# A change to a kernel

A Trainium2 kernel in raw Bass. Each change is traced through the code before it is run; then its result is given, and at the end why.

## The inputs

From the reference program:

~~~python
kernel_name = 'mk_gnn_preln_d2_gnn_r8_bb2b6b'
~~~

The reference program's inputs, by name, type and shape:

~~~text
x: float32 [6250, 128]
src: int32 [200000]
dst: int32 [200000]
edge_attr_64: float32 [200000, 64]
L0_gnn_W1: float32 [128, 64]
L0_gnn_b1: float32 [64]
L0_gnn_W2: float32 [64, 128]
L0_gnn_b2: float32 [128]
L1_gnn_We1: float32 [64, 128]
L1_gnn_be1: float32 [128]
L1_gnn_We2: float32 [128, 128]
L1_gnn_be2: float32 [128]
L1_gnn_Wlin: float32 [128, 128]
L1_gnn_Wn1: float32 [128, 128]
L1_gnn_bn1: float32 [128]
L1_gnn_Wn2: float32 [128, 128]
L1_gnn_bn2: float32 [128]
~~~

## The kernel

This version passes the check below. Parts that the changes do not touch are left out, as marked.

~~~python
import concourse.bass as bass
from concourse import mybir
from contextlib import ExitStack
fp32 = mybir.dt.float32
bf16 = mybir.dt.bfloat16
int32 = mybir.dt.int32
ALU = mybir.AluOpType
ACT = mybir.ActivationFunctionType
AX = mybir.AxisListType
P = 128
N_NODES, N_EDGES = 6250, 200000
F, HID, RBF = 128, 64, 64
NB = -(-N_NODES // P)
LAST_ROWS = N_NODES - (NB - 1) * P
W = 16
NW = NB * P // W
WB = P // W
WC = W * NB
CB = 7
CHUNKS = NB // CB
T = 2
UE = P * T
Q = 4
U = Q * T
GE = P * U
G = -(-N_EDGES // GE)
RING = 4
ITERS = G // RING
HALVES = -(-G // P)
FULL1 = N_EDGES // GE - P
TAIL = N_EDGES - (P + FULL1) * GE
G1 = G - P
UNITS = G * Q
NC = G * U
WP = NW // 4
FAR = 1024
EXACT = 256
PAD_DST = NB * P - 1
PARTS = 3
TW = PARTS * HID
EPS = 1e-5
# ... lines 42 to 44 left out
def gnn_kernel(nc, x, src, dst, edge_attr, W1, b1, W2, b2, We1, be1, We2, be2, Wlin, Wn1, bn1, Wn2, bn2, out):
    ctx = ExitStack()
    with ctx:
        def sb(name, shape, dt):
            return ctx.enter_context(nc.sbuf_tensor(name, shape, dt))
        def sem(name):
            return ctx.enter_context(nc.semaphore(name))
        gcn_table = [nc.dram_tensor(f"gcn_table{i}", (NB * P, TW), bf16, kind="Internal").ap() for i in range(2)]
        adjacency = nc.dram_tensor("adjacency", (NB, P, WB * WC), bf16, kind="Internal").ap()
        lin_table = nc.dram_tensor("lin_table", (NB * P, F), fp32, kind="Internal").ap()
        ident = sb("ident", [P, P], fp32)
        iota_f = sb("iota_f", [P, P], fp32)
        iota_u = sb("iota_u", [P, P, U], bf16)
        base_i = sb("base_i", [P, NB], int32)
        neg_base = sb("neg_base", [P, NB], fp32)
# ... lines 60 to 88 left out
        ADJ = 2 * WB * WC
        shared1 = sb("shared1", [P, 2 * ADJ // 4], fp32)
        shared2 = sb("shared2", [P, 2 * ADJ // 4], fp32)
        shared3 = sb("shared3", [P, 3 * NC], fp32)
        def part(mem, at, n, dt=fp32):
            v = mem[:, at:at + n]
            return v if dt is fp32 else v.bitcast(dt)
        def halves(v):
            return v.rearrange("p (k e) -> p k e", k=HALVES)
        RAW = HALVES * GE
        raw_d = halves(part(shared1, 0, RAW, int32))
        raw_s = halves(part(shared1, RAW, RAW, int32))
        raw_f = halves(part(shared1, 2 * RAW, RAW))
        dst_i = part(shared1, RAW, NC, int32)
        tmp_i = part(shared1, 0, NC, int32)
        pre = agg
        HOT = 2 * HALVES * Q * WP + UNITS + WC
        adj = [part(m, i * ADJ // 4, ADJ // 4, bf16) for m in (shared1, shared2) for i in range(2)]
        sq = part(shared2, 0, CB * F).rearrange("p (b f) -> p b f", f=F)
        dlo = part(shared2, CB * F, NC // 2, bf16)
        dhi = part(shared2, CB * F + NC // 2, NC // 2, bf16)
        idx_all = sb("idx_all", [P, NC], int32)
        dst_f = sb("dst_f", [P, NC], fp32)
        key = part(shared3, 0, NC)
        src_lo = part(shared3, NC, NC)
        key_b = part(shared3, 2 * NC, NC)
        um_i = sb("um_i", [P, 2, HALVES * Q], int32)
        um_f = sb("um_f", [P, 2, HALVES * Q], fp32)
        um_w = part(pre, 0, 2 * HALVES * Q * WP).rearrange("p (c w) -> p c w", w=WP)
        mm_i = sb("mm_i", [P, 2 * HALVES], int32)
        mm_f = sb("mm_f", [P, 2 * HALVES], fp32)
        unit_i = part(pre, 2 * HALVES * Q * WP, UNITS, int32)
        win_i = sb("win_i", [P, 4], int32)
        win_f = sb("win_f", [P, 4], fp32)
        win_lo = sb("win_lo", [P, 4], fp32)
        win_hi = sb("win_hi", [P, 4], fp32)
        win_t = sb("win_t", [P, 4], fp32)
        windows = sb("windows", [1, 2, NW], int32)
        iota_i = part(pre, HOT + P * U + NB * U, P, int32)
        col_i = part(pre, 2 * HALVES * Q * WP + UNITS, WC, int32)
        col_h = sb("col_h", [P, WC], mybir.dt.float16)
        iota_b = sb("iota_b", [P, P], bf16)
        blk_key = sb("blk_key", [P, NB], fp32)
        tile_lo = sb("tile_lo", [P, T, P], bf16)
        tile_col = sb("tile_col", [P, T, WC], bf16)
        counts = sb("counts", [P, NW], fp32)
        most = sb("most", [P, 1], fp32)
        over_f = sb("over_f", [1, 1], fp32)
        over_i = sb("over_i", [1, 1], int32)
        bounds = sb("bounds", [1, 2 * HALVES * P], int32)
        idx = sb("idx", [P, RING, U], int32)
        gat_w = part(shared2, 0, RING * U * F)
        gat = gat_w.rearrange("p (s u f) -> p s u f", s=RING, u=U)
        gat_b = gat_w.bitcast(bf16).rearrange("p (s c) -> p s c", s=RING)
        ea = part(shared2, RING * U * F, RING * U * RBF).rearrange("p (s c) -> p s c", s=RING)
        hch_in = part(shared2, CB * F, CB * HID).rearrange("p (b c) -> p b c", b=CB)
        hist_lo = part(pre, HOT, P * U, bf16).rearrange("p (s d u) -> p s d u", s=2, u=U)
        hist_hi = part(pre, HOT + P * U, NB * U, bf16).rearrange("p (s d u) -> p s d u", s=2, u=U)
        hot_b = part(shared3, 0, P * U // 2, bf16).rearrange("p (d u) -> p d u", u=U)
        dl_b = sb("dl_b", [P, U], bf16)
        dl_f = sb("dl_f", [P, U], fp32)
        hot_f = part(shared3, 0, U * P).rearrange("p (u d) -> p u d", u=U)
        ea_t = part(shared3, U * P, 4 * P)
        act_t = part(shared3, U * P + 4 * P, 8 * P).rearrange("p (h e) -> p h e", h=2)
        msg = part(shared3, U * P + 12 * P, 8 * F).rearrange("p (h i f) -> p h i f", h=2, i=4)
        c0 = sb("c0", [P, CB, F], fp32)
        c1 = sb("c1", [P, CB, F], fp32)
        hch = sb("hch", [P, CB, F], fp32)
        CHT = 3 * NC - CB * P
        assert CHT >= max(2 * NC, U * P + 12 * P + 8 * F)
        cht = part(shared3, CHT, CB * P).rearrange("p (b q) -> p b q", q=P)
        st = sb("st", [P, 4, CB], fp32)
        pa = ctx.enter_context(nc.psum_tensor("pa", [P, 2, 512], fp32))
        pb = ctx.enter_context(nc.psum_tensor("pb", [P, 2, 512], fp32))
        pc = ctx.enter_context(nc.psum_tensor("pc", [P, 512], fp32))
        pd = ctx.enter_context(nc.psum_tensor("pd", [P, 512], fp32))
        pa_f = pa[:, :, :].rearrange("p a b -> p (a b)")
        pb_f = pb[:, :, :].rearrange("p a b -> p (a b)")
        banks = [pa[:, 0, :], pa[:, 1, :], pb[:, 0, :], pb[:, 1, :]]
        deg_ps = pd[:, 0:NB]
        win_ps = [pa, pb]
# ... lines 170 to 178 left out
        act_done = sem("act_done")
        raw_fp = sem("raw_fp")
        turned = sem("turned")
        turned_out = sem("turned_out")
        mm_ready = sem("mm_ready")
        row_ready = sem("row_ready")
        bounds_ready = sem("bounds_ready")
        um_ready = sem("um_ready")
        um_rows = sem("um_rows")
        win_cols = sem("win_cols")
        win_rows = sem("win_rows")
        windows_ready = sem("windows_ready")
        tile_hot = [sem(f"tile_hot{t}") for t in range(T)]
        tile_used = [sem(f"tile_used{t}") for t in range(T)]
        win_ready = sem("win_ready")
        win_out = sem("win_out")
        adj_stored = [sem(f"adj_stored{i}") for i in range(2)]
        adj_loaded = [sem(f"adj_loaded{i}") for i in range(4)]
        sums_ready = [sem(f"sums_ready{i}") for i in range(2)]
        sums_out = [sem(f"sums_out{i}") for i in range(2)]
        most_ready = sem("most_ready")
        most_row = sem("most_row")
        over_ready = sem("over_ready")
        hist_hot = sem("hist_hot")
        hist_used = sem("hist_used")
        deg_ready = sem("deg_ready")
        class Node:
            def __init__(self, n):
                self.var = sem(f"{n}_var")
                self.std = sem(f"{n}_std")
                self.h = sem(f"{n}_h")
                self.turned = sem(f"{n}_turned")
                self.ht = sem(f"{n}_ht")
                self.mm = sem(f"{n}_mm")
                self.out = sem(f"{n}_out")
                self.stored = sem(f"{n}_stored")
        ln1, lin2, ln2 = Node("ln1"), Node("lin2"), Node("ln2")
# ... lines 216 to 220 left out
            def __init__(self, n):
                self.idx_ready = sem(f"{n}_idx_ready")
                self.gathered = [sem(f"{n}_gathered{s}") for s in range(RING)]
                self.rows_used = sem(f"{n}_rows_used")
                self.hot = sem(f"{n}_hot")
                self.summed = sem(f"{n}_summed")
                self.added = sem(f"{n}_added")
# ... lines 228 to 233 left out
        hid_mm = sem("hid_mm")
        hid_act = sem("hid_act")
        w_mm = sem("w_mm")
        msg_ready = sem("msg_ready")
        passed = sem("passed")
        shared_free = sem("shared_free")
        N_W = 17
        N_POOL = 11
        block = ctx.enter_context(nc.Block())
        def window_spans(eng, regs, b):
            for m in range(2):
                eng.load(regs[m * WB:(m + 1) * WB], windows[0:1, m, bass.ds(b * WB, WB)])
            return [(eng.snap(regs[w], min_val=0, max_val=UNITS - 1), eng.snap(regs[WB + w], min_val=1, max_val=UNITS))
                    for w in range(WB)]
        def first_block(eng, g):
            return eng.value_load(bounds[0:1, bass.ds(g, 1)], min_val=0, max_val=NB - 1)
        def end_block(eng, g):
            return eng.value_load(bounds[0:1, bass.ds(g + HALVES * P, 1)], min_val=1, max_val=NB)
        @block.sync
        def _(sp):
            sp.wait_ge(raw_set, 2)
            for raw, arr in ((raw_d, dst), (raw_s, src)):
                sp.dma_start(raw[:, 0, :], arr[0:P * GE].rearrange("(p e) -> p e", e=GE)).then_inc(raw_loaded, 16)
                sp.dma_start(raw[0:FULL1, 1, :],
                             arr[P * GE:(P + FULL1) * GE].rearrange("(p e) -> p e", e=GE)).then_inc(raw_loaded, 16)
# ... lines 259 to 263 left out
            def row(v, n):
                return v.rearrange("(a n) -> a n", a=1).to_broadcast([n, v.shape[0]])
# ... lines 266 to 272 left out
            for to, of in loads:
                sp.dma_start(to, of).then_inc(w_loaded, 16)
            def store_adj(b, i):
                sp.wait_ge(win_out, (b + 1) * WB + 2)
                sp.dma_start(adjacency[bass.ds(b, 1), :, :].rearrange("a p c -> p (a c)"), adj[i]).then_inc(adj_stored[i], 16)
            store_adj(0, 0)
            with sp.Fori(0, NB // 2) as it:
# ... lines 280 to 284 left out
            def store_table(i):
                sp.wait_ge(split_ready[i], CHUNKS)
                sp.dma_start(gcn_table[i].rearrange("(b p) c -> p b c", p=P), table_sb[:, :, :]).then_inc(table_stored[i], 16)
            with sp.If_ne(over, 0):
                store_table(0)
                store_table(1)
            with sp.Else():
                def load_adj(b, i):
                    sp.dma_start(adj[i], adjacency[bass.ds(b, 1), :, :].rearrange("a p c -> p (a c)")).then_inc(adj_loaded[i], 16)
                sp.wait_ge(adj_stored[0], 16 * (NB // 2 + 1))
                sp.wait_ge(adj_stored[1], 16 * (NB // 2))
# ... lines 296 to 306 left out
            with sp.Fori(0, CHUNKS) as c:
                sp.wait_ge(ln2.out, c + 1)
                sp.dma_start(rows[:, bass.ds(c * CB, CB), :], c1[:, :, :]).then_inc(ln2.stored, 16)
            def load_ea(g, s):
                rows = edge_attr[bass.ds(g * GE, GE), :].rearrange("(q p t) f -> p q (t f)", q=Q, t=T)
                sp.dma_start(ea[:, s, :].rearrange("p (q c) -> p q c", q=Q), rows).then_inc(ea_loaded[s], 16)
# ... lines 313 to 329 left out
            with sp.Fori(0, CHUNKS - 1) as c:
                sp.wait_ge(down.out, c + 1)
                sp.dma_start(out[bass.ds(c * (CB * P), CB * P), :].rearrange("(b p) f -> p b f", p=P),
                             c1[:, :, :]).then_inc(out_stored, 16)
            sp.wait_ge(down.out, CHUNKS)
            sp.dma_start(out[(NB - CB) * P:(NB - 1) * P, :].rearrange("(b p) f -> p b f", p=P),
                         c1[:, 0:CB - 1, :]).then_inc(out_stored, 16)
            sp.dma_start(out[(NB - 1) * P:N_NODES, :], c1[0:LAST_ROWS, CB - 1, :]).then_inc(out_stored, 16)
            sp.wait_ge(out_stored, 16 * (CHUNKS + 1))
        @block.gpsimd
        def _(pool):
            pool.memset(raw_d[:, 1, :], PAD_DST).then_inc(raw_set, 1)
            pool.iota(raw_s[:, 1, :], pattern=[[1, GE]], base=0, channel_multiplier=0).then_inc(raw_set, 1)
            pool.memset(xr[:, NB - 1, :], 0.0).then_inc(raw_set, 1)
            pool.iota(iota_i[:, :], pattern=[[1, P]], base=0, channel_multiplier=0).then_inc(pool_consts, 1)
            pool.iota(base_i[:, :], pattern=[[-P, NB]], base=0, channel_multiplier=0).then_inc(pool_consts, 1)
            pool.memset(ident[:, :], 0.0).then_inc(pool_consts, 1)
            pool.memset(ones3[:, :], 1.0).then_inc(pool_consts, 1)
            pool.memset(zeros_b[:, :], 0.0).then_inc(pool_consts, 1)
            pool.memset(eps_col[:, :], EPS).then_inc(pool_consts, 1)
            pool.iota(col_i[:, :], pattern=[[1, WC]], base=0, channel_multiplier=0).then_inc(pool_consts, 1)
            pool.iota(win_i[:, :], pattern=[[WP, 4]], base=0, channel_multiplier=1).then_inc(pool_consts, 1)
            pool.iota(unit_i[:, 0:Q * P], pattern=[[1, Q], [Q, P]], base=0, channel_multiplier=0).then_inc(pool_consts, 1)
            pool.iota(unit_i[:, Q * P:UNITS], pattern=[[1, Q], [Q, G1]], base=Q * P, channel_multiplier=0).then_inc(pool_consts, 1)
            pool.wait_ge(pool_consts, N_POOL - 1)
            pool.affine_select(out=ident[:, :], in_=ident[:, :], compare_op=ALU.not_equal, fill=1.0, base=0,
                               pattern=[[-1, P]], channel_multiplier=1).then_inc(pool_consts, 1)
            def gather(ps, table, dest, s):
                for j in range(U):
                    pool.indirect_dma_start(
                        out=dest(s, j), out_offset=None, in_=table,
                        in_offset=bass.IndirectOffsetOnAxis(ap=idx[:, s, j:j + 1], axis=0)).then_inc(ps.gathered[s], 16)
            def edge_pass(ps, table, dest):
                for s in range(RING):
                    pool.wait_ge(ps.idx_ready, s + 1)
                    gather(ps, table, dest, s)
                with pool.Fori(1, ITERS) as it:
                    for s in range(RING):
                        pool.wait_ge(ps.idx_ready, it * RING + (s + 1))
                        pool.wait_ge(ps.rows_used, it * RING + (s - RING + 1))
                        pool.sem_inc(passed, 1)
                        gather(ps, table, dest, s)
            pool.wait_ge(over_ready, 1)
            over = pool.alloc_register("over_pool")
            pool.load(over, over_i[0:1, 0:1])
            with pool.If_ne(over, 0):
                for i in range(2):
                    pool.wait_ge(table_stored[i], 16)
                    edge_pass(gcn[i], gcn_table[i], lambda s, j: gat_b[:, s, j * TW:(j + 1) * TW])
            pool.wait_ge(ln2.stored, 16 * CHUNKS)
            edge_pass(lin, lin_table, lambda s, j: gat[:, s, j, :])
        @block.scalar
        def _(act):
            mine = act.alloc_register("act_steps")
            act.reg_mov(mine, 0)
            def step(ins):
                ins.then_inc(act_done, 1)
                act.reg_add(mine, mine, 1)
                act.wait_ge(act_done, mine)
# ... lines 389 to 391 left out
            def transposes_out(nd, c, n):
                act.wait_ge(nd.turned, c + 1)
                act.wait_ge(nd.mm, c)
                act.activation(cht[0:n, :, :], pa_f[0:n, 0:CB * P].rearrange("p (b q) -> p b q", q=P),
                               ACT.Copy).then_inc(nd.ht, 1)
            def std(nd, c):
                act.wait_ge(nd.var, c + 1)
                act.activation(st[:, 2, :], st[:, 1, :], ACT.Sqrt, bias=eps_col[:, :], scale=1.0 / F).then_inc(nd.std, 1)
            act.wait_ge(pool_consts, N_POOL)
            with act.Fori(0, CHUNKS) as c:
                std(ln1, c)
                transposes_out(ln1, c, P)
                act.wait_ge(ln1.mm, c + 1)
                act.activation(tmsg[:, bass.ds(c * CB, CB), :],
                               pb[:, 0, 0:CB * HID].rearrange("p (b q) -> p b q", q=HID), ACT.Copy).then_inc(ln1.out, 1)
            act.wait_ge(deg_ready, 1)
            act.activation(deg_sb[:, :], deg_ps, ACT.Sqrt, bias=1.0).then_inc(deg_ready, 1)
            def next_idx(ps, g, s):
                act.activation(idx[:, s, :], idx_all[:, bass.ds(g * U, U)], ACT.Copy).then_inc(ps.idx_ready, 1)
            def first_idx(ps):
                for s in range(RING):
                    next_idx(ps, s, s)
            def after_gather(ps, it, s):
                act.wait_ge(ps.gathered[s], (it + 1) * (16 * U))
                next_idx(ps, (it + 1) * RING + s, s)
# ... lines 417 to 419 left out
            def sums_copy(i, b, bank):
                act.wait_ge(sums_ready[i], b + 1)
                act.activation(agg_gcn[:, bass.ds(b, 1), :].rearrange("p a c -> p (a c)"), bank[:, 0:TW],
                               ACT.Copy).then_inc(sums_out[i], 1)
            def build_block(b, i, stored, first=False):
                if not first:
                    act.wait_ge(adj_stored[i], stored)
                for w in range(WB):
                    n = b * WB + w
                    act.wait_ge(win_ready, n + 1)
                    act.activation(adj[i][:, w * WC:(w + 1) * WC].rearrange("p (h c) -> p h c", h=2),
                                   win_ps[w % 2][:, :, 0:WC // 2], ACT.Copy,
                                   accum_out=counts[:, bass.ds(n, 1)]).then_inc(win_out, 1)
                    if w == 1 and not first:
                        sums_copy(0, b - 1, sums[1 - i])
            act.wait_ge(shared_free, 1)
            build_block(0, 0, 0, first=True)
            with act.Fori(0, NB // 2) as it:
# ... lines 438 to 443 left out
            def gather_idx(i):
                first_idx(gcn[i])
                with act.Fori(0, ITERS - 1) as it:
                    for s in range(RING):
                        after_gather(gcn[i], it, s)
                for s in range(RING):
                    act.wait_ge(gcn[i].gathered[s], ITERS * 16 * U)
# ... lines 451 to 453 left out
            with act.Else():
                act.wait_ge(split_ready[1], CHUNKS)
                with act.Fori(0, NB // 4) as it:
                    for i in range(4):
# ... lines 458 to 467 left out
            def edge_act(g):
                act.wait_ge(ea_turned, g + 1)
                act.wait_ge(hid_mm, g)
                act.activation(ea_t[:, :], pd[:, :], ACT.Copy).then_inc(ea_out, 1)
                act.wait_ge(hid_mm, g + 1)
                act.wait_ge(w_mm, g)
                act.activation(act_t[:, :, :], pa[:, :, :], ACT.Silu, bias=be1_col[:, :]).then_inc(hid_act, 1)
# ... lines 475 to 489 left out
        def _(dve):
            mine = dve.alloc_register("dve_steps")
            dve.reg_mov(mine, 0)
            def step(ins):
                ins.then_inc(dve_done, 1)
                dve.reg_add(mine, mine, 1)
                dve.wait_ge(dve_done, mine)
            def bc(ap, n):
                return ap.rearrange("p (b a) -> p b a", a=1).to_broadcast([P, ap.shape[1], n])
            def lanes(t, g, n):
                return t[:, bass.ds(g * U, U)].rearrange("p (a u) -> p a u", a=1).to_broadcast([P, n, U])
            dve.wait_ge(pool_consts, N_POOL - 1)
            step(dve.tensor_copy(iota_f[:, :], iota_i[:, :]))
            step(dve.tensor_copy(iota_u[:, :, :], bc(iota_i[:, :], U)))
            step(dve.tensor_copy(neg_base[:, :], base_i[:, :]))
            step(dve.tensor_copy(iota_b[:, :], iota_i[:, :]))
            step(dve.tensor_copy(col_h[:, :], col_i[:, :]))
            step(dve.tensor_scalar(blk_key[:, :], neg_base[:, :], float(NB), None, ALU.mult))
            step(dve.tensor_copy(win_f[:, :], win_i[:, :]))
            dve.wait_ge(raw_loaded, 16 * 6)
            dve.tensor_copy(raw_f[:, :, :], raw_d[:, :, :]).then_inc(raw_fp, 1)
            by_unit = raw_d.rearrange("p k (q e) -> p (k q) e", q=Q)
            for m, op in enumerate((ALU.min, ALU.max)):
                step(dve.tensor_reduce(um_i[:, m, :], by_unit, AX.X, op))
                step(dve.tensor_reduce(mm_i[:, m * HALVES:(m + 1) * HALVES],
                                       um_i[:, m, :].rearrange("p (k q) -> p k q", q=Q), AX.X, op))
            step(dve.tensor_scalar(um_i[:, :, :], um_i[:, :, :], 4, None, ALU.arith_shift_right))
            step(dve.tensor_copy(um_f[:, :, :], um_i[:, :, :]))
            dve.tensor_copy(um_w[:, :, :], bc(um_f[:, :, :].rearrange("p m c -> p (m c)"), WP)).then_inc(um_ready, 1)
            step(dve.tensor_scalar(mm_i[:, :], mm_i[:, :], 7, None, ALU.arith_shift_right))
            step(dve.tensor_copy(mm_f[:, :], mm_i[:, :]))
            dve.tensor_scalar(mm_f[:, HALVES:2 * HALVES], mm_f[:, HALVES:2 * HALVES], 1.0, None, ALU.add).then_inc(mm_ready, 1)
            dve.wait_ge(row_ready, 1)
            dve.tensor_copy(bounds[:, :], row_ps).then_inc(bounds_ready, 1)
            def turned_copy(n, m, to):
                k, r = m // 2, m % 2
                gs = P if k == 0 else G1
                view = to[:, k * GE:k * GE + gs * U].rearrange("p (g j) -> p j g", j=U)[:, 4 * r:4 * r + 4, :]
                dve.wait_ge(turned, n + 1)
                dve.tensor_copy(view, banks[m].rearrange("p (j g) -> p j g", g=P)[:, :, 0:gs]).then_inc(turned_out, 1)
            for m in range(4):
                turned_copy(m, m, dst_f[:, :])
            for m in range(4):
                turned_copy(4 + m, m, idx_all[:, :])
            dve.wait_ge(turned_out, 8)
            step(dve.tensor_copy(dst_i, dst_f[:, :]))
            step(dve.tensor_scalar(tmp_i, dst_i, P - 1, None, ALU.bitwise_and))
            step(dve.tensor_copy(dlo, tmp_i))
            step(dve.tensor_scalar(tmp_i, dst_i, 7, None, ALU.arith_shift_right))
            step(dve.tensor_copy(dhi, tmp_i))
            step(dve.tensor_scalar(tmp_i, idx_all[:, :], P - 1, None, ALU.bitwise_and))
            step(dve.tensor_copy(src_lo, tmp_i))
            step(dve.tensor_scalar(tmp_i, idx_all[:, :], 7, None, ALU.arith_shift_right))
            dve.scalar_tensor_tensor(key, dst_f[:, :], float(NB), tmp_i, ALU.mult, ALU.add).then_inc(shared_free, 1)
            dve.wait_ge(shared_free, 1)
            dve.wait_ge(um_rows, 1)
            some = c0[0:WP, :, :].rearrange("p b f -> p (b f)")[:, 0:UNITS]
            which = c1[0:WP, :, :].rearrange("p b f -> p (b f)")[:, 0:UNITS]
            for i in range(4):
                step(dve.tensor_scalar(some, pa_f[0:WP, 0:UNITS], win_f[0:WP, i:i + 1], None, ALU.is_le))
                step(dve.scalar_tensor_tensor(some, pb_f[0:WP, 0:UNITS], win_f[0:WP, i:i + 1], some, ALU.is_ge, ALU.mult))
                step(dve.scalar_tensor_tensor(which, unit_i[0:WP, :], float(-FAR), some, ALU.add, ALU.mult))
                step(dve.tensor_reduce(win_lo[0:WP, i:i + 1], which, AX.X, ALU.min))
                step(dve.scalar_tensor_tensor(which, unit_i[0:WP, :], 1.0, some, ALU.add, ALU.mult))
                step(dve.tensor_reduce(win_hi[0:WP, i:i + 1], which, AX.X, ALU.max))
            step(dve.tensor_scalar(win_lo[0:WP, :], win_lo[0:WP, :], float(FAR), float(UNITS - 1), ALU.add, ALU.min))
            step(dve.tensor_scalar(win_t[0:WP, :], win_lo[0:WP, :], 1.0, None, ALU.add))
            dve.tensor_tensor(win_hi[0:WP, :], win_hi[0:WP, :], win_t[0:WP, :], ALU.max).then_inc(win_cols, 1)
            dve.wait_ge(win_rows, 1)
            dve.tensor_copy(windows[:, :, :], pa[0:1, :, 0:NW]).then_inc(windows_ready, 1)
            dve.wait_ge(w_loaded, 16 * (N_W - 3))
            dve.wait_ge(pool_consts, N_POOL)
            step(dve.tensor_copy(be2_hi[:, :], be2_rows[:, :]))
            step(dve.tensor_tensor(be2_res[:, :], be2_rows[:, :], be2_hi[:, :], ALU.subtract))
            step(dve.tensor_copy(be2_mid[:, :], be2_res[:, :]))
            step(dve.tensor_tensor(be2_lo[:, :], be2_res[:, :], be2_mid[:, :], ALU.subtract))
            step(dve.tensor_scalar(be2_res[:, :], be2_hi[:, :], ident[0:PARTS, 0:1], None, ALU.mult))
            step(dve.scalar_tensor_tensor(be2_res[:, :], be2_mid[:, :], ident[0:PARTS, 1:2], be2_res[:, :], ALU.mult, ALU.add))
            step(dve.scalar_tensor_tensor(be2_res[:, :], be2_lo[:, :], ident[0:PARTS, 2:3], be2_res[:, :], ALU.mult, ALU.add))
            for i in range(4):
                dve.tensor_copy(be2_parts[:, i, :], be2_res[:, :]).then_inc(consts, 1)
            def layernorm_relu(nd, c, rows):
                step(dve.tensor_reduce(st[:, 0, :], rows, AX.X, ALU.add))
                step(dve.tensor_scalar(st[:, 0, :], st[:, 0, :], -1.0 / F, None, ALU.mult))
                step(dve.tensor_tensor(c0[:, :, :], rows, bc(st[:, 0, :], F), ALU.add))
                step(dve.tensor_tensor(sq, c0[:, :, :], c0[:, :, :], ALU.mult))
                dve.tensor_reduce(st[:, 1, :], sq, AX.X, ALU.add).then_inc(nd.var, 1)
                dve.wait_ge(nd.std, c + 1)
                step(dve.reciprocal(st[:, 3, :], st[:, 2, :]))
                dve.wait_ge(nd.turned, c)
                dve.scalar_tensor_tensor(hch[:, :, :], c0[:, :, :], 0.0, bc(st[:, 3, :], F), ALU.max, ALU.mult).then_inc(nd.h, 1)
                dve.wait_ge(nd.h, c + 1)
            dve.wait_ge(x_loaded, 32)
# ... lines 583 to 595 left out
            def split_out(i, c, tm):
                t = table_sb[:, bass.ds(c * CB, CB), :]
                dve.sem_inc(passed, 1)
                step(dve.tensor_copy(t[:, :, 0:HID], tm))
                dve.sem_inc(passed, 1)
                step(dve.tensor_tensor(c0[:, :, 0:HID], tm, t[:, :, 0:HID], ALU.subtract))
                dve.sem_inc(passed, 1)
                step(dve.tensor_copy(t[:, :, HID:2 * HID], c0[:, :, 0:HID]))
                dve.tensor_tensor(t[:, :, 2 * HID:3 * HID], c0[:, :, 0:HID], t[:, :, HID:2 * HID],
                                  ALU.subtract).then_inc(split_ready[i], 1)
                dve.wait_ge(split_ready[i], c + 1)
            dve.wait_ge(ln1.out, CHUNKS)
            with dve.Fori(0, CHUNKS) as c:
                tm = tmsg[:, bass.ds(c * CB, CB), :]
# ... lines 610 to 613 left out
            def gcn_pass(ps):
                dve.reg_mov(pairs, 0)
                with dve.Fori(0, G) as g:
                    first, end = first_block(dve, g), end_block(dve, g)
                    with dve.Fori(first, end) as b:
                        step(dve.tensor_scalar(dl_b[:, :], dst_f[:, bass.ds(g * U, U)], neg_base[:, bass.ds(b, 1)], None, ALU.add))
                        dve.tensor_tensor(hot_b, iota_u[:, :, :],
                                          dl_b[:, :].rearrange("p (a u) -> p a u", a=1).to_broadcast([P, P, U]),
                                          ALU.is_equal).then_inc(ps.hot, 1)
                        dve.reg_add(pairs, pairs, 1)
                        dve.wait_ge(ps.summed, pairs)
                        a = agg_gcn[:, bass.ds(b, 1), :].rearrange("p a c -> p (a c)")
                        dve.tensor_tensor(a, a, pc[:, 0:TW], ALU.add).then_inc(ps.added, 1)
                    dve.sem_inc(ps.rows_used, 1)
                dve.wait_ge(ps.added, pairs)
                dve.sem_inc(passed, 1)
            units = dve.alloc_register("units_dve")
            dve.reg_mov(units, 0)
            ranges = [dve.alloc_register(f"range_dve{i}") for i in range(2 * WB)]
            dve.wait_ge(windows_ready, 1)
            def build_block(b):
                spans = window_spans(dve, ranges, b)
                step(dve.tensor_scalar(key_b, key, blk_key[:, bass.ds(b, 1)], None, ALU.add))
                dve.sem_inc(passed, 1)
                for w in range(WB):
                    with dve.Fori(*spans[w]) as u:
                        dve.reg_add(units, units, 1)
                        for t in range(T):
                            at = bass.ds(u * T + t, 1)
                            dve.wait_ge(tile_used[t], units)
                            dve.sem_inc(passed, 1)
                            dve.tensor_scalar(tile_lo[:, t, :], iota_b[:, :], src_lo[:, at], None, ALU.is_equal)
                            dve.tensor_scalar(tile_col[:, t, :], col_h[:, :], key_b[:, at], float(-WC * w),
                                              ALU.subtract, ALU.is_equal).then_inc(tile_hot[t], 1)
                dve.wait_ge(tile_hot[T - 1], units)
                dve.sem_inc(passed, 1)
            with dve.Fori(0, NB) as b:
                build_block(b)
            dve.wait_ge(win_out, NW + 2)
            dve.tensor_reduce(most[:, :], counts[:, :], AX.X, ALU.max).then_inc(most_ready, 1)
            dve.wait_ge(most_row, 1)
            step(dve.tensor_reduce(over_f[:, :], pa[0:1, 0, 0:P], AX.X, ALU.max))
            dve.tensor_scalar(over_i[:, :], over_f[:, :], float(EXACT), None, ALU.is_ge).then_inc(over_ready, 1)
            dve.wait_ge(over_ready, 1)
            over = dve.alloc_register("over_dve")
            dve.load(over, over_i[0:1, 0:1])
            dve.wait_ge(sums_out[0], NB + 2)
            with dve.If_ne(over, 0):
                step(dve.memset(agg[:, :], 0.0))
                dve.sem_inc(passed, 1)
                gcn_pass(gcn[0])
                dve.wait_ge(table_stored[0], 16)
            def gcn_sum(c):
                blocks = bass.ds(c * CB, CB)
                a = agg_gcn[:, blocks, :]
                tm = tmsg[:, blocks, :]
                step(dve.tensor_tensor(c0[:, :, 0:HID], a[:, :, 0:HID], a[:, :, HID:2 * HID], ALU.add))
                step(dve.tensor_tensor(c0[:, :, 0:HID], c0[:, :, 0:HID], a[:, :, 2 * HID:3 * HID], ALU.add))
                step(dve.tensor_tensor(c0[:, :, 0:HID], c0[:, :, 0:HID], tm, ALU.add))
                step(dve.tensor_tensor(c0[:, :, 0:HID], c0[:, :, 0:HID], bc(dinv[:, blocks], HID), ALU.mult))
                return tm, a
            def all_rows(ap):
                return ap.rearrange("p (a n) -> p a n", a=1).to_broadcast([P, CB, ap.shape[1]])
# ... lines 677 to 688 left out
            with dve.Fori(0, CHUNKS) as c:
                rows = xr[:, bass.ds(c * CB, CB), :]
                tm, a = gcn_sum(c)
                dve.wait_ge(lin2.turned, c)
                dve.tensor_copy(hch_in[:, :, :], c0[:, :, 0:HID]).then_inc(lin2.h, 1)
                step(dve.tensor_tensor(rows, rows, all_rows(b2_all[:, :]), ALU.add))
                dve.wait_ge(lin2.mm, c + 1)
# ... lines 696 to 703 left out
            def lin_group(g, it, s):
# ... lines 705 to 708 left out
                for h in range(2):
                    dve.tensor_tensor(msg[:, h, :, :], pb[:, h, :].rearrange("p (i f) -> p i f", f=F),
                                      rows[:, h, :, :], ALU.mult).then_inc(msg_ready, 1)
                dve.wait_ge(msg_ready, g * 2 + 2)
                dve.sem_inc(lin.rows_used, 1)
                with dve.Fori(first, end) as b:
                    step(dve.tensor_scalar(dl_f[:, :], dst_f[:, bass.ds(g * U, U)], neg_base[:, bass.ds(b, 1)], None, ALU.add))
                    dve.tensor_tensor(hot_f[:, :, :], iota_f[:, :].rearrange("p (a d) -> p a d", a=1).to_broadcast([P, U, P]),
                                      bc(dl_f[:, :], P), ALU.is_equal).then_inc(lin.hot, 1)
                    dve.reg_add(pairs, pairs, 1)
                    dve.wait_ge(lin.summed, pairs)
                    a = agg_lin[:, bass.ds(b, 1), :].rearrange("p a c -> p (a c)")
                    dve.tensor_tensor(a, a, pc[:, 0:F], ALU.add).then_inc(lin.added, 1)
            with dve.Fori(0, ITERS) as it:
                for s in range(RING):
# ... lines 724 to 726 left out
            with dve.Fori(0, CHUNKS) as c:
                blocks = bass.ds(c * CB, CB)
                dve.wait_ge(up.turned, c)
                dve.sem_inc(passed, 1)
                dve.tensor_copy(c0[:, :, :], agg_lin[:, blocks, :]).then_inc(up.h, 1)
                dve.wait_ge(down.mm, c + 1)
                dve.wait_ge(out_stored, c * 16)
                dve.tensor_tensor(c1[:, :, :], xr[:, blocks, :], pa_f[:, 0:CB * F].rearrange("p (b q) -> p b q", q=F),
                                  ALU.add).then_inc(down.out, 1)
        @block.tensor
        def _(pe):
# ... lines 738 to 773 left out
            def turn(nd, c, rows, n):
                pe.wait_ge(nd.h, c + 1)
                pe.wait_ge(nd.ht, c)
                pe.sem_inc(passed, 1)
                for j in range(CB):
                    last = pe.transpose(pa_f[0:n, j * P:(j + 1) * P], rows(j), ident[:, :])
                last.then_inc(nd.turned, 1)
            pe.wait_ge(w_loaded, 16 * (N_W - 3))
            pe.wait_ge(windows_ready, 1)
            with pe.Fori(0, CHUNKS) as c:
                turn(ln1, c, lambda j: hch[:, j, :], P)
                pe.wait_ge(ln1.ht, c + 1)
                pe.wait_ge(ln1.out, c)
                for j in range(CB):
                    last = pe.matmul(pb[:, 0, j * HID:(j + 1) * HID], cht[:, j, :], w1_sb[:, :], start=True, stop=True)
                last.then_inc(ln1.mm, 1)
            pe.matmul(deg_ps, zeros_b[:, :], zeros_b[:, 0:NB], start=True, stop=False).then_inc(hist_used, 1)
            with pe.Fori(0, ITERS * RING // 2) as it:
                for s in range(2):
# ... lines 793 to 795 left out
                    last.then_inc(hist_used, 1)
            pe.matmul(deg_ps, zeros_b[:, :], zeros_b[:, 0:NB], start=False, stop=True).then_inc(deg_ready, 1)
            units = pe.alloc_register("units_pe")
            pe.reg_mov(units, 0)
            ranges = [pe.alloc_register(f"range_pe{i}") for i in range(2 * WB)]
            for t in range(T):
                pe.sem_inc(tile_used[t], 1)
            def edge_sum(ps, first):
                for h in range(2):
                    last = pe.matmul(ps[:, h, 511:512], zeros_b[:, :], zeros_b[:, 0:1], start=first, stop=not first)
                return last
            def convolve(i, b, block, bank):
                pe.wait_ge(sums_out[i], b + 1)
                pe.sem_inc(passed, 1)
                by_source = block.rearrange("p (d h) -> p h d", h=NB)
                for h in range(NB):
                    last = pe.matmul(bank[:, 0:TW], by_source[:, h, :], table_sb[:, h, :], start=(h == 0), stop=(h == NB - 1))
                return last.then_inc(sums_ready[i], 1)
            def build_block(b, i, first=False):
                spans = window_spans(pe, ranges, b)
                for w in range(WB):
                    ps = win_ps[w % 2]
                    pe.wait_ge(win_out, b * WB + w + 1)
                    pe.sem_inc(passed, 1)
                    edge_sum(ps, True)
                    with pe.Fori(*spans[w]) as u:
                        pe.reg_add(units, units, 1)
                        for t in range(T):
                            pe.wait_ge(tile_hot[t], units)
                            for h in range(2):
                                last = pe.matmul(ps[:, h, 0:WC // 2], tile_lo[:, t, :],
                                                 tile_col[:, t, h * WC // 2:(h + 1) * WC // 2], start=False, stop=False)
                            last.then_inc(tile_used[t], 1)
                    edge_sum(ps, False).then_inc(win_ready, 1)
                    if w == 0 and not first:
                        pe.wait_ge(win_out, b * WB + 2)
                        convolve(0, b - 1, adj[1 - i], sums[1 - i])
            pe.wait_ge(ln1.out, CHUNKS)
            pe.wait_ge(deg_ready, 2)
            build_block(0, 0, first=True)
            pe.wait_ge(split_ready[0], CHUNKS)
            with pe.Fori(0, NB // 2) as it:
                build_block(it * 2 + 1, 1)
                build_block(it * 2 + 2, 0)
            pe.wait_ge(win_out, NW + 2)
            convolve(0, NB - 1, adj[0], sums[0])
# ... lines 842 to 867 left out
            with pe.Else():
                pe.wait_ge(split_ready[1], CHUNKS)
                with pe.Fori(0, NB // 4) as it:
                    for i in range(4):
# ... lines 872 to 889 left out
            def turn_ea(g, it, s, parts=1):
                pe.wait_ge(ea_loaded[s], (it + 1) * 16 + (16 if parts == 2 else 0))
                pe.wait_ge(ea_out, g)
                for i in range(4):
                    last = pe.transpose(pd[:, i * P:(i + 1) * P], ea[:, s, i * P:(i + 1) * P], ident[:, :])
                last.then_inc(ea_turned, 1)
            def layer1(g):
                pe.wait_ge(ea_out, g + 1)
                pe.wait_ge(hid_act, g)
                for h in range(2):
                    half = slice(h * RBF, (h + 1) * RBF)
                    last = pe.matmul(pa[:, h, :], we1_sb[half, :], ea_t[half, :], start=True, stop=True)
                last.then_inc(hid_mm, 1)
            def layer2(g):
                pe.wait_ge(hid_act, g + 1)
                pe.wait_ge(msg_ready, g * 2)
                for h in range(2):
                    pe.matmul(pb[:, h, :], ones3[:, :], be2_parts[:, :, :].rearrange("p i f -> p (i f)"),
                              start=True, stop=False)
                    for i in range(4):
                        last = pe.matmul(pb[:, h, i * F:(i + 1) * F], act_t[:, h, i * P:(i + 1) * P], we2_sb[:, :],
                                         start=False, stop=(i == 3))
                last.then_inc(w_mm, 1)
            def lin_group(g, it, s, more=True, parts=1):
                first, end = first_block(pe, g), end_block(pe, g)
                if more:
# ... lines 916 to 939 left out
            with pe.Fori(0, CHUNKS) as c:
# ... lines 941 to 944 left out
                pe.matmul(pb_f[:, 0:512], wn1_sb[:, :], rows[:, 0:512], start=True, stop=True)
                pe.matmul(pb_f[:, 512:CB * P], wn1_sb[:, :], rows[:, 512:CB * P], start=True, stop=True).then_inc(up.mm, 1)
                pe.wait_ge(up.out, c + 1)
                for j in range(CB):
                    last = pe.matmul(pa_f[:, j * F:(j + 1) * F], hch[:, j, :], wn2_sb[:, :], start=True, stop=True)
                last.then_inc(down.mm, 1)
_INS = ['x', 'src', 'dst', 'edge_attr_64', 'L0_gnn_W1', 'L0_gnn_b1', 'L0_gnn_W2', 'L0_gnn_b2', 'L1_gnn_We1', 'L1_gnn_be1',
        'L1_gnn_We2', 'L1_gnn_be2', 'L1_gnn_Wlin', 'L1_gnn_Wn1', 'L1_gnn_bn1', 'L1_gnn_Wn2', 'L1_gnn_bn2']
def kernel(**inputs):
# ... lines 954 to 959 left out
    for name in _INS:
        a = _np.ascontiguousarray(inputs[name])
        arrays[f"in_{name}_dram"] = a
        args.append(nc.dram_tensor(f"in_{name}_dram", a.shape, _mybir.dt.from_np(a.dtype), kind="ExternalInput").ap())
    args.append(nc.dram_tensor("out_dram", (N_NODES, F), _mybir.dt.float32, kind="ExternalOutput").ap())
# ... lines 965 to 968 left out
~~~

## The check

Each version is built for the chip and then run in the instruction-level simulator with its race detector on. The run must end, and the outputs must be finite and agree with the reference within bounds. A version can fail by a data race, a semaphore race, a deadlock, NaN or inf, wrong values, a read of memory that it has not written, or a refusal by the build. The simulator fills memory that was never written with NaN and refuses most reads of bytes that still belong to an earlier tile. The race detector takes semaphore waits and drains, with what follows from them, as order. Queue order serves between TensorE's matmuls and transposes, except in the row-tile case below; on another engine it does not order a compute instruction's write after an earlier compute instruction's read, whatever the distance. It also counts as data races, when nothing orders them, two engines on one PSUM bank and 32-partition quadrant, reads included; two matmuls from different row tiles of one tiling mode into one bank and quadrant; and two Pool instructions in which different Q7 cores both read or both write the same 16 partitions, the cores being counted from each operand's start partition. A wait on an engine's compute instruction covers its earlier compute instructions. Most reads of SBUF or PSUM bytes last written under another tensor's name are refused, padding included.

## Change 1, to the kernel above

~~~diff
--- before.py
+++ after.py
@@ -109,9 +109,8 @@
         dhi = part(shared2, CB * F + NC // 2, NC // 2, bf16)
         idx_all = sb("idx_all", [P, NC], int32)
         dst_f = sb("dst_f", [P, NC], fp32)
-        key = part(shared3, 0, NC)
-        src_lo = part(shared3, NC, NC)
-        key_b = part(shared3, 2 * NC, NC)
+        keys = [part(shared3, 0, NC), part(shared3, 2 * NC, NC)]
+        src_lo = part(shared3, NC, NC // 2, bf16)
         um_i = sb("um_i", [P, 2, HALVES * Q], int32)
         um_f = sb("um_f", [P, 2, HALVES * Q], fp32)
         um_w = part(pre, 0, 2 * HALVES * Q * WP).rearrange("p (c w) -> p c w", w=WP)
@@ -127,10 +126,9 @@
         iota_i = part(pre, HOT + P * U + NB * U, P, int32)
         col_i = part(pre, 2 * HALVES * Q * WP + UNITS, WC, int32)
         col_h = sb("col_h", [P, WC], mybir.dt.float16)
-        iota_b = sb("iota_b", [P, P], bf16)
-        blk_key = sb("blk_key", [P, NB], fp32)
-        tile_lo = sb("tile_lo", [P, T, P], bf16)
-        tile_col = sb("tile_col", [P, T, WC], bf16)
+        iota_t = sb("iota_t", [P, P, T], bf16)
+        loop_lo = sb("loop_lo", [P, P, T], bf16)
+        loop_col = sb("loop_col", [P, T, WC], bf16)
         counts = sb("counts", [P, NW], fp32)
         most = sb("most", [P, 1], fp32)
         over_f = sb("over_f", [1, 1], fp32)
@@ -154,6 +152,8 @@
         c0 = sb("c0", [P, CB, F], fp32)
         c1 = sb("c1", [P, CB, F], fp32)
         hch = sb("hch", [P, CB, F], fp32)
+        head_col = c0[:, :, :].rearrange("p b f -> p (b f)")[:, 0:T * WC // 2].bitcast(bf16).rearrange("p (t c) -> p t c", t=T)
+        head_lo = c1[:, 0, :].bitcast(bf16).rearrange("p (d t) -> p d t", t=T)
         CHT = 3 * NC - CB * P
         assert CHT >= max(2 * NC, U * P + 12 * P + 8 * F)
         cht = part(shared3, CHT, CB * P).rearrange("p (b q) -> p b q", q=P)
@@ -188,6 +188,10 @@
         win_cols = sem("win_cols")
         win_rows = sem("win_rows")
         windows_ready = sem("windows_ready")
+        key_ready = [sem(f"key_ready{i}") for i in range(2)]
+        key_used = [sem(f"key_used{i}") for i in range(2)]
+        head_hot = sem("head_hot")
+        head_used = sem("head_used")
         tile_hot = [sem(f"tile_hot{t}") for t in range(T)]
         tile_used = [sem(f"tile_used{t}") for t in range(T)]
         win_ready = sem("win_ready")
@@ -243,7 +247,7 @@
         def window_spans(eng, regs, b):
             for m in range(2):
                 eng.load(regs[m * WB:(m + 1) * WB], windows[0:1, m, bass.ds(b * WB, WB)])
-            return [(eng.snap(regs[w], min_val=0, max_val=UNITS - 1), eng.snap(regs[WB + w], min_val=1, max_val=UNITS))
+            return [(eng.snap(regs[w], min_val=1, max_val=UNITS - 1), eng.snap(regs[WB + w], min_val=2, max_val=UNITS))
                     for w in range(WB)]
         def first_block(eng, g):
             return eng.value_load(bounds[0:1, bass.ds(g, 1)], min_val=0, max_val=NB - 1)
@@ -369,6 +373,15 @@
                         pool.wait_ge(ps.rows_used, it * RING + (s - RING + 1))
                         pool.sem_inc(passed, 1)
                         gather(ps, table, dest, s)
+            pool.wait_ge(shared_free, 1)
+            pool.wait_ge(ln1.out, CHUNKS)
+            pool.tensor_scalar(keys[1], keys[0], float(-P * NB), None, ALU.add).then_inc(key_ready[1], 1)
+            pool.wait_ge(key_ready[1], 1)
+            with pool.Fori(0, NB // 2) as it:
+                for i in range(2):
+                    pool.wait_ge(key_used[i], it + 1)
+                    pool.sem_inc(passed, 1)
+                    pool.tensor_scalar(keys[i], keys[i], float(-2 * P * NB), None, ALU.add).then_inc(key_ready[i], 1)
             pool.wait_ge(over_ready, 1)
             over = pool.alloc_register("over_pool")
             pool.load(over, over_i[0:1, 0:1])
@@ -501,10 +514,9 @@
             dve.wait_ge(pool_consts, N_POOL - 1)
             step(dve.tensor_copy(iota_f[:, :], iota_i[:, :]))
             step(dve.tensor_copy(iota_u[:, :, :], bc(iota_i[:, :], U)))
+            step(dve.tensor_copy(iota_t[:, :, :], bc(iota_i[:, :], T)))
             step(dve.tensor_copy(neg_base[:, :], base_i[:, :]))
-            step(dve.tensor_copy(iota_b[:, :], iota_i[:, :]))
             step(dve.tensor_copy(col_h[:, :], col_i[:, :]))
-            step(dve.tensor_scalar(blk_key[:, :], neg_base[:, :], float(NB), None, ALU.mult))
             step(dve.tensor_copy(win_f[:, :], win_i[:, :]))
             dve.wait_ge(raw_loaded, 16 * 6)
             dve.tensor_copy(raw_f[:, :, :], raw_d[:, :, :]).then_inc(raw_fp, 1)
@@ -540,7 +552,8 @@
             step(dve.tensor_scalar(tmp_i, idx_all[:, :], P - 1, None, ALU.bitwise_and))
             step(dve.tensor_copy(src_lo, tmp_i))
             step(dve.tensor_scalar(tmp_i, idx_all[:, :], 7, None, ALU.arith_shift_right))
-            dve.scalar_tensor_tensor(key, dst_f[:, :], float(NB), tmp_i, ALU.mult, ALU.add).then_inc(shared_free, 1)
+            dve.scalar_tensor_tensor(keys[0], dst_f[:, :], float(NB), tmp_i, ALU.mult, ALU.add).then_inc(shared_free, 1)
+            dve.sem_inc(key_ready[0], 1)
             dve.wait_ge(shared_free, 1)
             dve.wait_ge(um_rows, 1)
             some = c0[0:WP, :, :].rearrange("p b f -> p (b f)")[:, 0:UNITS]
@@ -552,7 +565,7 @@
                 step(dve.tensor_reduce(win_lo[0:WP, i:i + 1], which, AX.X, ALU.min))
                 step(dve.scalar_tensor_tensor(which, unit_i[0:WP, :], 1.0, some, ALU.add, ALU.mult))
                 step(dve.tensor_reduce(win_hi[0:WP, i:i + 1], which, AX.X, ALU.max))
-            step(dve.tensor_scalar(win_lo[0:WP, :], win_lo[0:WP, :], float(FAR), float(UNITS - 1), ALU.add, ALU.min))
+            step(dve.tensor_scalar(win_lo[0:WP, :], win_lo[0:WP, :], float(FAR + 1), float(UNITS - 1), ALU.add, ALU.min))
             step(dve.tensor_scalar(win_t[0:WP, :], win_lo[0:WP, :], 1.0, None, ALU.add))
             dve.tensor_tensor(win_hi[0:WP, :], win_hi[0:WP, :], win_t[0:WP, :], ALU.max).then_inc(win_cols, 1)
             dve.wait_ge(win_rows, 1)
@@ -631,24 +644,38 @@
             dve.reg_mov(units, 0)
             ranges = [dve.alloc_register(f"range_dve{i}") for i in range(2 * WB)]
             dve.wait_ge(windows_ready, 1)
-            def build_block(b):
+            def columns(to, i, tile, w):
+                return dve.tensor_scalar(to, col_h[:, :], keys[i][:, bass.ds(tile, 1)], float(-WC * w), ALU.subtract, ALU.is_equal)
+            def sources(to, tile):
+                return dve.tensor_tensor(to[:, :, :], iota_t[:, :, :],
+                                         src_lo[:, bass.ds(tile, T)].rearrange("p (a t) -> p a t", a=1).to_broadcast([P, P, T]),
+                                         ALU.is_equal)
+            def build_block(b, i, k, first=False):
                 spans = window_spans(dve, ranges, b)
-                step(dve.tensor_scalar(key_b, key, blk_key[:, bass.ds(b, 1)], None, ALU.add))
+                dve.wait_ge(key_ready[i], k + 1)
                 dve.sem_inc(passed, 1)
                 for w in range(WB):
-                    with dve.Fori(*spans[w]) as u:
+                    second, end = spans[w]
+                    head = second * T - T
+                    dve.wait_ge(head_used, b * WB + w)
+                    sources(head_lo, head)
+                    columns(head_col[:, 0, :], i, head, w)
+                    columns(head_col[:, 1, :], i, head + 1, w).then_inc(head_hot, 1)
+                    if w == 0 and not first:
+                        dve.wait_ge(tile_hot[T - 1], units)
+                        dve.sem_inc(key_used[1 - i], 1)
+                    with dve.Fori(second, end) as u:
                         dve.reg_add(units, units, 1)
-                        for t in range(T):
-                            at = bass.ds(u * T + t, 1)
-                            dve.wait_ge(tile_used[t], units)
-                            dve.sem_inc(passed, 1)
-                            dve.tensor_scalar(tile_lo[:, t, :], iota_b[:, :], src_lo[:, at], None, ALU.is_equal)
-                            dve.tensor_scalar(tile_col[:, t, :], col_h[:, :], key_b[:, at], float(-WC * w),
-                                              ALU.subtract, ALU.is_equal).then_inc(tile_hot[t], 1)
-                dve.wait_ge(tile_hot[T - 1], units)
-                dve.sem_inc(passed, 1)
-            with dve.Fori(0, NB) as b:
-                build_block(b)
+                        dve.wait_ge(tile_used[0], units)
+                        columns(loop_col[:, 0, :], i, u * T, w)
+                        dve.wait_ge(tile_used[1], units)
+                        sources(loop_lo, u * T).then_inc(tile_hot[0], 1)
+                        columns(loop_col[:, 1, :], i, u * T + 1, w).then_inc(tile_hot[1], 1)
+            build_block(0, 0, 0, first=True)
+            with dve.Fori(0, NB // 2) as it:
+                build_block(it * 2 + 1, 1, it)
+                build_block(it * 2 + 2, 0, it + 1)
+            dve.wait_ge(key_ready[1], NB // 2 + 1)
             dve.wait_ge(win_out, NW + 2)
             dve.tensor_reduce(most[:, :], counts[:, :], AX.X, ALU.max).then_inc(most_ready, 1)
             dve.wait_ge(most_row, 1)
@@ -811,6 +838,11 @@
                 for h in range(NB):
                     last = pe.matmul(bank[:, 0:TW], by_source[:, h, :], table_sb[:, h, :], start=(h == 0), stop=(h == NB - 1))
                 return last.then_inc(sums_ready[i], 1)
+            def tile_counts(ps, lo, col, t):
+                for h in range(2):
+                    last = pe.matmul(ps[:, h, 0:WC // 2], lo[:, :, t], col[:, t, h * WC // 2:(h + 1) * WC // 2],
+                                     start=False, stop=False)
+                return last
             def build_block(b, i, first=False):
                 spans = window_spans(pe, ranges, b)
                 for w in range(WB):
@@ -818,14 +850,16 @@
                     pe.wait_ge(win_out, b * WB + w + 1)
                     pe.sem_inc(passed, 1)
                     edge_sum(ps, True)
+                    pe.wait_ge(head_hot, b * WB + w + 1)
+                    pe.sem_inc(passed, 1)
+                    for t in range(T):
+                        last = tile_counts(ps, head_lo, head_col, t)
+                    last.then_inc(head_used, 1)
                     with pe.Fori(*spans[w]) as u:
                         pe.reg_add(units, units, 1)
                         for t in range(T):
                             pe.wait_ge(tile_hot[t], units)
-                            for h in range(2):
-                                last = pe.matmul(ps[:, h, 0:WC // 2], tile_lo[:, t, :],
-                                                 tile_col[:, t, h * WC // 2:(h + 1) * WC // 2], start=False, stop=False)
-                            last.then_inc(tile_used[t], 1)
+                            tile_counts(ps, loop_lo, loop_col, t).then_inc(tile_used[t], 1)
                     edge_sum(ps, False).then_inc(win_ready, 1)
                     if w == 0 and not first:
                         pe.wait_ge(win_out, b * WB + 2)
~~~

### Trace

1. Hunks, in diff order.
- `key`, `key_b` become `keys[0]` (shared3 words 0..1567) and `keys[1]` (3136..4703). `src_lo` becomes bf16 in words 1568..2351.
- `iota_b`, `blk_key`, `tile_lo`, `tile_col` go; `iota_t`, `loop_lo`, `loop_col` come.
- `head_col` lies in `c0`, `head_lo` in `c1`.
- Six semaphores are new: `key_ready`×2, `key_used`×2, `head_hot`, `head_used`.
- The `window_spans` bounds rise to 1 and 2.
- Pool computes `keys[1]`, then subtracts two blocks in place, 24 trips × 2.
- DVE setup: `iota_t` is copied, `keys[0]` is written, and `key_ready[0]` gets a `sem_inc`.
- `win_lo` gets `FAR + 1`.
- DVE `build_block` treats a head unit outside the loop and is unrolled as one block plus 24 pairs.
- PE adds `tile_counts` and the head matmuls.

2. Constants: NB=49, WC=784, WB=8, NW=392, GE=1024, G=196, UNITS=784, NC=1568, T=2. NC = UNITS·T, so tile `u*T+1` ends at 1567 for u=783, inside both `keys` and `src_lo`.

3. Views. `head_col` needs T·WC = 1568 bf16 = 784 words, and `c0` has 7·128 = 896. `head_lo` needs 256 bf16 = 128 words, which is `c1[:, 0, :]`. `src_lo` needs 1568 bf16 = 784 words, ending below `keys[1]`. The SBUF growth is 512+512−256−196−512 = 60 bytes per partition, with `loop_col` the size of `tile_col`, so the growth is small.

4. Is every unit still counted exactly once? For a first unit k, `which` gives k−1024, and +1025 gives k+1. The head is unit k and the loop runs k+1..end. With a single unit, end = max(k+1, k+2) = k+2; unit k+1 is compared but holds no edge of the window, adding zeros. For k=783: min(784, 783)=783, so the head is 782, which lies before the first overlapping unit and adds zeros; the loop takes 783 once. A window with no unit gives min(0+1025, 783)=783 and end 784. So second ≥ 1, end ≥ 2, the loop always makes a trip, and head `second*T - T` is at least 0.

5. Key values. The keys are at most 6271·49+48 = 307327; subtracting multiples of 6272 stays below 2^24 and is exact in fp32. `keys[1]` starts at −6272, block 1. Block 3 (it=1) waits `key_ready[1]` ≥ 2, after one −12544: −3·6272. Block 2 waits `key_ready[0]` ≥ 2 (DVE's increment and Pool's first): −2·6272. Block 48 has k=24 and waits for 25 = 1+24. `src_lo` values 0..127 are exact in bf16, as is `iota_t`.

6. Can Pool overwrite `keys[0]` while DVE still reads it for block 0? Pool waits `key_used[0]` ≥ 1. DVE raises it in block 1 at w=0 after `dve.wait_ge(tile_hot[T - 1], units)`. There `units` is still block 0's total, and `tile_hot[1]` rides on the last `columns` of block 0. A wait on that instruction covers earlier ones, head columns included; step 4 shows no window lacks a loop trip. In a middle trip, block 2it+2 releases `keys[1]` the same way. The last releases bring both counters to 24, as Pool needs.

7. Pool against itself: the first in-place write of `keys[0]` follows Pool's read of it. `pool.wait_ge(key_ready[1], 1)` stands between. Later updates of `keys[0]` wait for `key_used[0]`, which DVE gives only after it waited for the previous `key_ready[0]`. The same chain holds for `keys[1]`. Operands are SBUF, same partitions for input and output, so each Q7 core stays on its own 16. The Trainium skill's GPSIMD page says consecutive Pool instructions are no barrier between cores; no cross-core access arises here.

8. `keys[1]` overlaps `cht` (3808..4703). ACT writes it and PE reads it in ln1. Pool waits `ln1.out` ≥ 7; the last `ln1.out` activation follows `ln1.mm` ≥ 7, so both accesses are covered. The name is `shared3` for all, so no foreign-name read occurs. Pool's read of `keys[0]` is covered by `shared_free`.

9. Semaphore race on `key_ready[0]`, with two incrementing engines? DVE's `sem_inc` may run before its `scalar_tensor_tensor` completes, but `dve.wait_ge(shared_free, 1)` follows for the data. Block 0's wait for 1 can be met only by that increment: Pool's first needs `key_used[0]`, raised later in DVE's stream. Each later Pool increment likewise follows the previous DVE wait. No ambiguous wait.

10. Head buffers. Window n on DVE waits `head_used` ≥ n, so PE has finished both head tiles of window n−1 before `sources(head_lo, …)` writes. PE waits `head_hot` ≥ n+1, attached to the last `columns`, covering the three writes. Window 0 waits for 0; at n=391 DVE waits for 391, and PE raises it to 392.

11. Loop buffers: does `loop_lo`, now shared by both tiles, get overwritten too early? `loop_col[:, 0]` waits `tile_used[0]` ≥ units; `loop_lo` and `loop_col[:, 1]` follow the wait on `tile_used[1]` ≥ units. First trip: both hold 1 from PE's `sem_inc`. Unit 2 needs 2, after PE read t=0 and t=1. PE t=0 waits `tile_hot[0]`, carried by `sources`, later than `columns` for t=0. PE t=1 waits `tile_hot[1]`. All reads are closed.

12. `c0` and `c1` users around the phase. `split_out` ends with `dve.wait_ge(split_ready[i], c + 1)`, and `which` users go through `step`. Lines 610 to 613 are partly unseen. Afterwards DVE waits `win_out` ≥ NW+2, behind PE's last `win_ready`, so PE's head reads are done before `gcn_sum` writes `c0`. DVE's own last key reads are covered by the same chain before `hot_b`. Pool's final update of `keys[1]` is covered by `key_ready[1]` ≥ 25 = 1+24; it also covers Pool's earlier update of `keys[0]`.

13. Deadlock? Pool's loop precedes `over_ready` and needs only DVE releases. Block b's key was released in block b−1, w=0, before it is wanted. DVE's head wait needs PE's previous head, and PE's wait for `win_out` needs earlier windows. At w=0 PE finishes the tiles before `convolve`, and ACT's `sums_copy` comes after it copies w=1, whose PE work follows the convolution. No cycle forms.

14. PSUM: `edge_sum(ps, True)` still clears each bank's bits first; the head and loop matmuls use `start=False` on columns 0..391, so the first overwrites and the rest add. The matmuls stay in TensorE order. `lo[:, :, t]` is a stationary operand of 128 columns with step 2; its partition is dim 0. That is an ordinary access pattern.

15. DVE operands: `sources` reads two bf16 SBUF tensors both starting at partition 0, so the quadrant hang has no ground. `columns` uses one fp32 pointer scalar and an immediate. The `passed` increments dropped in the loop carry no data order in any printed wait. The remaining unknown is build capacity: six more semaphores and more DVE expressions over 16 snapped values; PE already compiles three copies of `window_spans`.

16. Forecast: no fault follows from the printed lines. The riskiest new access is Pool's in-place write of `keys[i]` against DVE's scalar reads, closed by `dve.wait_ge(tile_hot[T - 1], units)` before `key_used[1 - i]`. A pass is expected, with residual risk in unseen capacity.

Verdict before the run: it passes the check (chance of passing: 84 in 100).

### Result

The version passed the check.

## Why change 1 passed

A near version failed with a data race:

~~~text
RaceCondition: Single-core race (core 0)
WRITE(shared3) without proper synchronization with prior op WRITE(shared3) which is Pool instruction #68, but this WRITE is only synchronized with Pool instructions through #67.
Prior Instruction I-316 :  PL TensorScalarPtr wait:S[key_used1]>=R[Pool_tmp_311] out=[dt.float32@shared3_set+3136:[[4704, 128], [1, 1568]]] in=[dt.float32@shared3_set+3136:[[4704, 128], [1, 1568]], -12544] op0=AluOpType.add reverse0=False op1=AluOpType.bypass reverse1=False apply_transpose=False is_tensor_scalar_addr=False is_scalar_tensor_tensor=False is_tensor_tensor_scan=False negate_second_output=False  update:S[key_ready1]++1
[cut]
~~~

From that version to this one:

~~~diff
--- before.py
+++ after.py
@@ -127,4 +127,5 @@
         col_i = part(pre, 2 * HALVES * Q * WP + UNITS, WC, int32)
         col_h = sb("col_h", [P, WC], mybir.dt.float16)
+        iota_t = sb("iota_t", [P, P, T], bf16)
         loop_lo = sb("loop_lo", [P, P, T], bf16)
         loop_col = sb("loop_col", [P, T, WC], bf16)
@@ -380,4 +381,5 @@
                 for i in range(2):
                     pool.wait_ge(key_used[i], it + 1)
+                    pool.sem_inc(passed, 1)
                     pool.tensor_scalar(keys[i], keys[i], float(-2 * P * NB), None, ALU.add).then_inc(key_ready[i], 1)
             pool.wait_ge(over_ready, 1)
@@ -513,4 +515,5 @@
             step(dve.tensor_copy(iota_f[:, :], iota_i[:, :]))
             step(dve.tensor_copy(iota_u[:, :, :], bc(iota_i[:, :], U)))
+            step(dve.tensor_copy(iota_t[:, :, :], bc(iota_i[:, :], T)))
             step(dve.tensor_copy(neg_base[:, :], base_i[:, :]))
             step(dve.tensor_copy(col_h[:, :], col_i[:, :]))
@@ -645,5 +648,5 @@
                 return dve.tensor_scalar(to, col_h[:, :], keys[i][:, bass.ds(tile, 1)], float(-WC * w), ALU.subtract, ALU.is_equal)
             def sources(to, tile):
-                return dve.tensor_tensor(to[:, :, :], iota_u[:, :, 0:T],
+                return dve.tensor_tensor(to[:, :, :], iota_t[:, :, :],
                                          src_lo[:, bass.ds(tile, T)].rearrange("p (a t) -> p a t", a=1).to_broadcast([P, P, T]),
                                          ALU.is_equal)
@@ -673,4 +676,5 @@
                 build_block(it * 2 + 1, 1, it)
                 build_block(it * 2 + 2, 0, it + 1)
+            dve.wait_ge(key_ready[1], NB // 2 + 1)
             dve.wait_ge(win_out, NW + 2)
             dve.tensor_reduce(most[:, :], counts[:, :], AX.X, ALU.max).then_inc(most_ready, 1)
~~~

The easiest place to break is Pool's last update of `keys[1]`. Block 48 reads `keys[0]`, yet at w=0 it raises `key_used[1 - i]`, here `key_used[1]`, to 24. Pool then runs its final `pool.tensor_scalar(keys[i], ...)` on shared3 words 3136 to 4703, though no later block needs that key. DVE's last key wait in the blocks, `key_ready[0]` at 25, covers Pool's earlier instructions but not this one. `dve.wait_ge(key_ready[1], NB // 2 + 1)` closes it: one initial increment plus 24 updates make 25, and DVE passes this before `over_ready` and all later phases.

The near version lacks that wait. Its message names I-316, the update of `keys[1]` at offset 3136, as Pool #68, and says the later write is synchronized only through #67, which fits the wait on `key_ready[0]`. The later writer is not named; likely it is ScalarE writing `cht` (from word 3808) in a later node.

The rule comes from the check's text and the message: outside TensorE's own matmuls and transposes, a write needs a chain of waits or drains from the earlier write, and a wait on an engine's compute instruction covers its earlier compute instructions but not its later ones.

On a chip. No chip run of this version is shown, and a pass in the simulator leaves that open.

The trace in hindsight. The forecast was right. Step 12 decided it: it found that "Pool's final update of `keys[1]` is covered by `key_ready[1]` ≥ 25 = 1+24", exactly the wait missing in the near version. Step 16 ranked another access, the key reads guarded by `tile_hot[T - 1]`, as riskiest; that guard is real as well. The recount gives 60 bytes of growth, keys of at most 307327, `cht` from word 3808 and 24 releases of each key. Step 12 left lines 610 to 613 open, and step 15 left build capacity open; the pass settles both for the build and the simulator.

To carry over. When another engine refreshes ping-pong buffers ahead of use, check that its last refresh, which no consumer reads, is still waited for before the shared memory gets its next user; a wait on the other buffer's earlier update does not cover it.
